# A change to a kernel

A Trainium2 kernel in raw Bass. Each change is traced through the code before it is run; then its result is given, and at the end why.

## The inputs

The reference program's inputs, by name, type and shape:

~~~text
r_dense_features: float32 [512, 128]
ids: int32 [512, 26]
tbl_0: float32 [12500, 128]
tbl_1: float32 [125000, 128]
tbl_2: float32 [12500, 128]
tbl_3: float32 [12500, 128]
tbl_4: float32 [12500, 128]
tbl_5: float32 [1250, 128]
tbl_6: float32 [1000, 128]
tbl_7: float32 [12500, 128]
tbl_8: float32 [1250, 128]
tbl_9: float32 [12500, 128]
tbl_10: float32 [1000, 128]
tbl_11: float32 [1000, 128]
tbl_12: float32 [1000, 128]
tbl_13: float32 [12500, 128]
tbl_14: float32 [1250, 128]
tbl_15: float32 [12500, 128]
tbl_16: float32 [1250, 128]
tbl_17: float32 [12500, 128]
tbl_18: float32 [1000, 128]
tbl_19: float32 [1000, 128]
tbl_20: float32 [1000, 128]
tbl_21: float32 [1000, 128]
tbl_22: float32 [1000, 128]
tbl_23: float32 [1000, 128]
tbl_24: float32 [1000, 128]
tbl_25: float32 [1000, 128]
W_top1: float32 [607, 512]
b_top1: float32 [512]
W_top2: float32 [512, 256]
b_top2: float32 [256]
W_top3: float32 [256, 1]
~~~

## The kernel

This version passes the check below.

~~~python
from contextlib import ExitStack
import concourse.bass as bass
from concourse import mybir
F32 = mybir.dt.float32
BF16 = mybir.dt.bfloat16
I32 = mybir.dt.int32
I16 = mybir.dt.int16
ALU = mybir.AluOpType
ACT = mybir.ActivationFunctionType
P = 128
BATCH = 512
EMB = 128
TABLES = 26
FEATS = TABLES + 1
SLOTS = 32
TILES = BATCH // P
QUADS = P // SLOTS
GROUPS = P // QUADS
PICKED = 8
GATHERED = TABLES - PICKED
PICK_ROWS = 1000
EMB_TILES = 3
COL_RING = 4
RING = 3
CHUNKS = 8
PR = PICK_ROWS // CHUNKS
PR16 = PR // 16 * 16
TURN = 4
TURNS = [(f, min(f + TURN, GATHERED + 1)) for f in range(0, GATHERED + 1, TURN)]
NT = len(TURNS)
RB = 3
BLOCKS = FEATS // RB
BLOCK_LEN = [FEATS - 1 - RB * k for k in range(BLOCKS)]
BLOCK_AT = [RB * sum(BLOCK_LEN[:k]) for k in range(BLOCKS)]
PAIRS = BLOCK_AT[-1] + RB * BLOCK_LEN[-1]
KC = -(-PAIRS // P)
H1 = 512
H2 = 256
N1 = H1 // P
N2 = H2 // P
GRAM_HALF = GROUPS // 2
PICK_TURNS = [0, 1, 2, 3, 4, 5, 7, 8]
TILE_TURNS = [
    {"gram0": 10, "gram1": 10, "rows": 11, "cols": 12, "layer1": 12, "layer2": 12},
    {"gram0": 12, "gram1": 13, "rows": 14, "cols": 15, "layer1": 15, "layer2": 15},
    {"gram0": 15, "gram1": 16, "rows": 17, "cols": 18, "layer1": 19, "layer2": 19},
    {"gram0": 20, "gram1": 20, "rows": 20, "cols": 20, "layer1": 20, "layer2": 20},
]
def dlrm_program(nc, dense, ids_rows, ids_cols, tables, w1, w2, small, out):
    with ExitStack() as ctx:
        def sb(name, shape, dt):
            return ctx.enter_context(nc.sbuf_tensor(name, shape, dt))
        def bank(name):
            return ctx.enter_context(nc.psum_tensor(name, [P, 512], F32))
        def sem(name):
            return ctx.enter_context(nc.semaphore(name))
        row_ids = sb("row_ids", [P, TILES, TABLES], I32)
        col_ids = sb("col_ids", [P, COL_RING, BATCH], I32)
        col_ids16 = sb("col_ids16", [P, COL_RING, BATCH], I16)
        chunk_row = sb("chunk_row", [P, CHUNKS], I32)
        chunk_rows = sb("chunk_rows", [P, CHUNKS, BATCH], I16)
        dense_sb = sb("dense_sb", [P, TILES, EMB], F32)
        emb = sb("emb", [P, EMB_TILES, GATHERED, EMB], F32)
        embT = sb("embT", [P, BATCH, SLOTS], F32)
        denseT = sb("denseT", [P, BATCH], F32)
        ident = sb("ident", [P, P], F32)
        ones = sb("ones", [P, P], F32)
        table = sb("table", [P, RING, CHUNKS, EMB], F32)
        rest = sb("rest", [P, 2, CHUNKS, EMB], F32)
        last_part = sb("last_part", [P, 2, CHUNKS, EMB], BF16)
        one_hot = sb("one_hot", [P, 2, CHUNKS, BATCH], BF16)
        dots = sb("dots", [P, 2, FEATS, GROUPS], F32)
        pairs = sb("pairs", [GROUPS, 2, QUADS, KC * P], F32)
        pairsT = sb("pairsT", [P, KC, P], F32)
        w1_sb = sb("w1_sb", [P, KC + 2, H1], F32)
        w1_dense = sb("w1_dense", [P, H1], F32)
        w2_sb = sb("w2_sb", [P, N1, H2], F32)
        small_sb = sb("small_sb", [P, N1 + N2 + N2], F32)
        h1 = sb("h1", [P, N1, P], F32)
        h2 = sb("h2", [P, N2, P], F32)
        y_sb = sb("y_sb", [1, BATCH], F32)
        b1 = small_sb[:, 0:N1]
        b2 = small_sb[:, N1:N1 + N2]
        w3 = small_sb[:, N1 + N2:N1 + 2 * N2]
        turn_ps = [bank("turn_ps0"), bank("turn_ps1")]
        pick_ps = [bank("pick_ps0"), bank("pick_ps1")]
        gram_ps = [bank("gram_ps0"), bank("gram_ps1")]
        row_ps = [bank("row_ps0"), bank("row_ps1")]
        layer1_ps = pick_ps
        y_ps = pick_ps[0]
        cols_ps = row_ps[0]
        layer2_ps = [row_ps[1], row_ps[0]]
        row_ids_in = sem("row_ids_in")
        col_ids_in = [sem(f"col_ids_in{j}") for j in range(PICKED)]
        dense_in = sem("dense_in")
        weights_in = sem("weights_in")
        table_in = [sem(f"table_in{j}") for j in range(PICKED)]
        rows_in = [[sem(f"rows_in{t}_{k}") for k in range(NT)] for t in range(TILES)]
        out_stored = sem("out_stored")
        ones_set = sem("ones_set")
        ident_set = sem("ident_set")
        chunk_row_set = sem("chunk_row_set")
        chunk_rows_set = sem("chunk_rows_set")
        ids16_set = sem("ids16_set")
        pads_set = sem("pads_set")
        w1_dense_set = sem("w1_dense_set")
        rest_set = sem("rest_set")
        parts_set = sem("parts_set")
        one_hot_set = sem("one_hot_set")
        picked = sem("picked")
        picked_out = sem("picked_out")
        turned = sem("turned")
        turned_out = sem("turned_out")
        gram_done = sem("gram_done")
        gram_out = sem("gram_out")
        rows_done = sem("rows_done")
        rows_out = [sem("rows_out_dve"), sem("rows_out_act")]
        cols_done = sem("cols_done")
        cols_out = sem("cols_out")
        layer1_done = sem("layer1_done")
        layer1_out = [sem("layer1_out_act"), sem("layer1_out_dve")]
        layer2_done = sem("layer2_done")
        layer2_out = [sem("layer2_out_act"), sem("layer2_out_dve")]
        y_done = sem("y_done")
        y_out = sem("y_out")
        even_blocks = (BLOCKS + 1) // 2
        odd_blocks = BLOCKS // 2
        def blocks_out(t, k):
            return t * (even_blocks if k % 2 == 0 else odd_blocks) + k // 2 + 1
        def row_block_views(t, k):
            n, at = BLOCK_LEN[k], BLOCK_AT[k]
            src = row_ps[k % 2][0:GROUPS, 0:RB * P].rearrange("p (r q f) -> p r q f", r=RB, q=QUADS)
            dst = pairs[:, t % 2, :, at:at + RB * n].rearrange("p q (r c) -> p r q c", r=RB)
            return dst, src[:, :, :, FEATS - n:FEATS]
        def upper_half(x):
            return x.bitcast(BF16).rearrange("p c (d e) -> p c d e", e=2)[:, :, :, 1]
        block = ctx.enter_context(nc.Block())
        @block.sync
        def _(sp):
            sp.dma_start(row_ids[:], ids_rows).then_inc(row_ids_in, 16)
            for j in range(PICKED):
                if j >= RING:
                    sp.wait_ge(picked, j - RING + 1)
                if j >= COL_RING:
                    sp.wait_ge(ids16_set, j - COL_RING + 1)
                sp.dma_start(col_ids[:, j % COL_RING], ids_cols[:, j]).then_inc(col_ids_in[j], 16)
                rows = tables[GATHERED + j].rearrange("(p c) d -> p c d", c=CHUNKS)
                sp.dma_start(table[0:PR16, j % RING], rows[0:PR16]).then_inc(table_in[j], 16)
                sp.dma_start(table[PR16:PR, j % RING], rows[PR16:PR]).then_inc(table_in[j], 16)
                if j == 0:
                    sp.dma_start(dense_sb[:], dense).then_inc(dense_in, 16)
                if j == RING - 1:
                    sp.dma_start(w1_sb[:], w1).then_inc(weights_in, 16)
                    sp.dma_start(w2_sb[:], w2).then_inc(weights_in, 16)
                    sp.dma_start(small_sb[:], small).then_inc(weights_in, 16)
            sp.wait_ge(y_out, TILES)
            sp.dma_start(out, y_sb[:]).then_inc(out_stored, 16)
            sp.wait_ge(out_stored, 16)
        @block.gpsimd
        def _(pool):
            nc.gpsimd.iota(chunk_row[:], [[1, CHUNKS]], base=0, channel_multiplier=CHUNKS).then_inc(chunk_row_set, 1)
            pool.wait_ge(ones_set, 1)
            nc.gpsimd.affine_select(out=ident[:], in_=ones[:], compare_op=ALU.is_equal, fill=0.0, base=0,
                                    pattern=[[-1, P]], channel_multiplier=1).then_inc(ident_set, 1)
            pool.wait_ge(row_ids_in, 16)
            for t in range(TILES):
                for k, (f0, f1) in enumerate(TURNS):
                    if t >= EMB_TILES:
                        pool.wait_ge(turned, (t - EMB_TILES) * NT + k + 1)
                    for f in range(max(f0, 1), f1):
                        pool.indirect_dma_start(
                            emb[:, t % EMB_TILES, f - 1], None, tables[f - 1],
                            bass.IndirectOffsetOnAxis(ap=row_ids[:, t, f - 1:f], axis=0)).then_inc(rows_in[t][k], 16)
        @block.tensor
        def _(pe):
            turns_made = 0
            def turn_until(n):
                nonlocal turns_made
                while turns_made < n:
                    x = turns_made
                    t, k = x // NT, x % NT
                    f0, f1 = TURNS[k]
                    if x == 0:
                        pe.wait_ge(ident_set, 1)
                        pe.wait_ge(dense_in, 16)
                    pe.wait_ge(rows_in[t][k], 16 * (f1 - max(f0, 1)))
                    if x >= 2:
                        pe.wait_ge(turned_out, x - 1)
                    for f in range(f0, f1):
                        rows = dense_sb[:, t] if f == 0 else emb[:, t % EMB_TILES, f - 1]
                        mm = pe.transpose(turn_ps[x % 2][:, (f - f0) * P:(f - f0 + 1) * P], rows, ident[:])
                    mm.then_inc(turned, 1)
                    turns_made += 1
            for j in range(PICKED):
                turn_until(PICK_TURNS[j])
                pe.wait_ge(table_in[j], 32)
                pe.wait_ge(one_hot_set, j + 1)
                if j >= 2:
                    pe.wait_ge(picked_out, j - 1)
                parts = [upper_half(table[0:PR, j % RING]), upper_half(rest[0:PR, j % 2]), last_part[0:PR, j % 2]]
                for n, part in enumerate(parts):
                    if n == 1:
                        pe.wait_ge(parts_set, j + 1)
                    for c in range(CHUNKS):
                        mm = pe.matmul(pick_ps[j % 2][:], part[:, c], one_hot[0:PR, j % 2, c],
                                       start=(n == 0 and c == 0), stop=(n == 2 and c == CHUNKS - 1))
                mm.then_inc(picked, 1)
            for t in range(TILES):
                due = TILE_TURNS[t]
                for half in range(2):
                    turn_until(due[f"gram{half}"])
                    if half == 0:
                        pe.wait_ge(turned_out, (t + 1) * NT)
                        if t == 0:
                            pe.wait_ge(picked_out, PICKED)
                            pe.wait_ge(pads_set, 2)
                    if t >= 1:
                        pe.wait_ge(gram_out, 2 * (t - 1) + half + 1)
                    for g in range(GRAM_HALF):
                        for q in range(QUADS):
                            b = t * P + q * GROUPS + half * GRAM_HALF + g
                            mm = pe.matmul(gram_ps[half][q * SLOTS:(q + 1) * SLOTS, g * FEATS:(g + 1) * FEATS],
                                           embT[:, b, :], embT[:, b, 0:FEATS], start=True, stop=True,
                                           tile_position=(0, q * SLOTS))
                    mm.then_inc(gram_done, 1)
                turn_until(due["rows"])
                pe.wait_ge(gram_out, 2 * (t + 1))
                if t >= 1:
                    pe.wait_ge(y_out, t)
                for k in range(BLOCKS):
                    if k >= 2:
                        pe.wait_ge(rows_out[k % 2], blocks_out(t, k - 2))
                    for r in range(RB):
                        mm = pe.transpose(row_ps[k % 2][0:GROUPS, r * P:(r + 1) * P],
                                          dots[:, t % 2, RB * k + r, :], ident[:])
                    mm.then_inc(rows_done, 1)
                turn_until(due["cols"])
                pe.wait_ge(rows_out[0], blocks_out(t, BLOCKS - 1))
                pe.wait_ge(rows_out[1], blocks_out(t, BLOCKS - 2))
                if t == 0:
                    pe.wait_ge(pads_set, 3)
                for c in range(KC):
                    for q in range(QUADS):
                        at = c * P + q * GROUPS
                        mm = pe.transpose(cols_ps[:, at:at + GROUPS], pairs[:, t % 2, q, c * P:(c + 1) * P],
                                          ident[0:GROUPS, 0:GROUPS])
                mm.then_inc(cols_done, 1)
                turn_until(due["layer1"])
                if t == 0:
                    pe.wait_ge(w1_dense_set, 1)
                if t >= 1:
                    pe.wait_ge(y_out, t)
                for n in range(N1):
                    dst = layer1_ps[n // 2][:, (n % 2) * P:(n % 2 + 1) * P]
                    pe.matmul(dst, w1_dense[:, n * P:(n + 1) * P], denseT[:, t * P:(t + 1) * P], start=True, stop=False)
                    if n == 0:
                        pe.wait_ge(cols_out, t + 1)
                    for c in range(KC):
                        mm = pe.matmul(dst, w1_sb[:, 2 + c, n * P:(n + 1) * P], pairsT[:, c],
                                       start=False, stop=(c == KC - 1))
                    if n % 2 == 1:
                        mm.then_inc(layer1_done, 1)
                turn_until(due["layer2"])
                for n in range(N2):
                    for c in range(N1):
                        if n == 0 and c % 2 == 0:
                            pe.wait_ge(layer1_out[c // 2], 2 * (t + 1))
                        mm = pe.matmul(layer2_ps[n][:, 0:P], w2_sb[:, c, n * P:(n + 1) * P], h1[:, c],
                                       start=(c == 0), stop=(c == N1 - 1))
                    mm.then_inc(layer2_done, 1)
                for c in range(N2):
                    pe.wait_ge(layer2_out[c], t + 1)
                    mm = pe.matmul(y_ps[0:1, 0:P], w3[:, c:c + 1], h2[:, c], start=(c == 0), stop=(c == N2 - 1))
                mm.then_inc(y_done, 1)
        @block.scalar
        def _(act):
            turns_out = 0
            def turn_until(n):
                nonlocal turns_out
                while turns_out < n:
                    x = turns_out
                    t, k = x // NT, x % NT
                    f0, f1 = TURNS[k]
                    src = turn_ps[x % 2][:, 0:(f1 - f0) * P].rearrange("p (f b) -> p f b", f=f1 - f0)
                    act.wait_ge(turned, x + 1)
                    if f0 == 0:
                        nc.scalar.copy(denseT[:, t * P:(t + 1) * P], src[:, 0])
                    nc.scalar.copy(embT[:, t * P:(t + 1) * P, f0:f1].rearrange("p b f -> p f b"),
                                   src).then_inc(turned_out, 1)
                    turns_out += 1
            act.wait_ge(chunk_row_set, 1)
            nc.scalar.copy(chunk_rows[:], chunk_row[:].rearrange("p (c o) -> p c o", o=1)
                           .to_broadcast([P, CHUNKS, BATCH])).then_inc(chunk_rows_set, 1)
            def narrow_ids(j):
                act.wait_ge(col_ids_in[j], 16)
                if j >= COL_RING:
                    act.wait_ge(one_hot_set, j - COL_RING + 1)
                nc.scalar.copy(col_ids16[:, j % COL_RING], col_ids[:, j % COL_RING]).then_inc(ids16_set, 1)
            for j in range(COL_RING):
                narrow_ids(j)
            for j in range(PICKED):
                turn_until(PICK_TURNS[j])
                act.wait_ge(picked, j + 1)
                nc.scalar.copy(embT[:, :, GATHERED + 1 + j], pick_ps[j % 2][:]).then_inc(picked_out, 1)
                if j + COL_RING < PICKED:
                    narrow_ids(j + COL_RING)
            for t in range(TILES):
                due = TILE_TURNS[t]
                turn_until(due["gram0"])
                turn_until(due["gram1"])
                turn_until(due["rows"])
                if t >= 2:
                    act.wait_ge(cols_done, t - 1)
                for k in range(1, BLOCKS, 2):
                    act.wait_ge(rows_done, t * BLOCKS + k + 1)
                    dst, src = row_block_views(t, k)
                    nc.scalar.copy(dst, src).then_inc(rows_out[1], 1)
                turn_until(due["cols"])
                turn_until(due["layer1"])
                if t == 0:
                    act.wait_ge(weights_in, 48)
                act.wait_ge(layer1_done, 2 * t + 1)
                if t >= 1:
                    act.wait_ge(layer2_done, 2 * t)
                for n in range(2):
                    nc.scalar.activation(h1[:, n], layer1_ps[0][:, n * P:(n + 1) * P], ACT.Relu,
                                         bias=b1[:, n:n + 1]).then_inc(layer1_out[0], 1)
                turn_until(due["layer2"])
                act.wait_ge(layer2_done, 2 * t + 1)
                if t >= 1:
                    act.wait_ge(y_done, t)
                nc.scalar.activation(h2[:, 0], layer2_ps[0][:, 0:P], ACT.Relu,
                                     bias=b2[:, 0:1]).then_inc(layer2_out[0], 1)
        @block.vector
        def _(dve):
            nc.vector.memset(ones[:], 1.0).then_inc(ones_set, 1)
            nc.vector.memset(embT[:, 0:BATCH // 2, FEATS:SLOTS], 0.0).then_inc(pads_set, 1)
            nc.vector.memset(embT[:, BATCH // 2:BATCH, FEATS:SLOTS], 0.0).then_inc(pads_set, 1)
            nc.vector.memset(pairs[:, :, :, PAIRS:KC * P], 0.0).then_inc(pads_set, 1)
            for j in range(PICKED):
                dve.wait_ge(table_in[j], 32)
                if j >= 2:
                    dve.wait_ge(picked, j - 1)
                whole = table[0:PR, j % RING]
                nc.vector.tensor_tensor(rest[0:PR, j % 2], whole, upper_half(whole), ALU.subtract).then_inc(rest_set, 1)
                if j == 0:
                    dve.wait_ge(chunk_rows_set, 1)
                dve.wait_ge(ids16_set, j + 1)
                nc.vector.tensor_tensor(one_hot[0:PR, j % 2], chunk_rows[0:PR],
                                        col_ids16[0:PR, j % COL_RING:j % COL_RING + 1].to_broadcast([PR, CHUNKS, BATCH]),
                                        ALU.is_equal).then_inc(one_hot_set, 1)
                dve.wait_ge(rest_set, j + 1)
                left = rest[0:PR, j % 2]
                nc.vector.tensor_tensor(last_part[0:PR, j % 2], left, upper_half(left), ALU.subtract).then_inc(parts_set, 1)
            dve.wait_ge(weights_in, 48)
            nc.vector.tensor_tensor(w1_dense[:], w1_sb[:, 0], w1_sb[:, 1], ALU.add).then_inc(w1_dense_set, 1)
            for t in range(TILES):
                for half in range(2):
                    dve.wait_ge(gram_done, 2 * t + half + 1)
                    if t >= 2:
                        dve.wait_ge(rows_done, (t - 1) * BLOCKS)
                    src = gram_ps[half][:, 0:GRAM_HALF * FEATS].rearrange("p (g f) -> p g f", f=FEATS)
                    dst = dots[:, t % 2, :, half * GRAM_HALF:(half + 1) * GRAM_HALF].rearrange("p f g -> p g f")
                    nc.vector.tensor_copy(dst, src).then_inc(gram_out, 1)
                if t >= 2:
                    dve.wait_ge(cols_done, t - 1)
                for k in range(0, BLOCKS, 2):
                    dve.wait_ge(rows_done, t * BLOCKS + k + 1)
                    dst, src = row_block_views(t, k)
                    nc.vector.tensor_copy(dst, src).then_inc(rows_out[0], 1)
                dve.wait_ge(cols_done, t + 1)
                if t >= 1:
                    dve.wait_ge(layer1_done, 2 * t)
                nc.vector.tensor_copy(pairsT[:].rearrange("p c b -> p (c b)"), cols_ps[:, 0:KC * P]).then_inc(cols_out, 1)
                dve.wait_ge(layer1_done, 2 * (t + 1))
                for n in range(2, N1):
                    nc.vector.tensor_scalar(h1[:, n], layer1_ps[1][:, (n - 2) * P:(n - 1) * P], b1[:, n:n + 1], 0.0,
                                            ALU.add, ALU.max).then_inc(layer1_out[1], 1)
                dve.wait_ge(layer2_done, 2 * (t + 1))
                nc.vector.tensor_scalar(h2[:, 1], layer2_ps[1][:, 0:P], b2[:, 1:2], 0.0,
                                        ALU.add, ALU.max).then_inc(layer2_out[1], 1)
                dve.wait_ge(y_done, t + 1)
                nc.vector.tensor_copy(y_sb[0:1, t * P:(t + 1) * P], y_ps[0:1, 0:P]).then_inc(y_out, 1)
def kernel(**inputs):
    import numpy as np
    import concourse.bacc as bacc
    from concourse.bass_utils import run_bass_kernel_spmd
    nc = bacc.Bacc("TRN2", target_bir_lowering=False, num_devices=1)
    arrays = {}
    def dram(name, array):
        array = np.ascontiguousarray(array)
        arrays[name] = array
        return nc.dram_tensor(name, array.shape, mybir.dt.from_np(array.dtype), kind="ExternalInput").ap()
    ids = np.asarray(inputs["ids"])
    ids_rows = dram("ids_rows", ids.reshape(TILES, P, TABLES).transpose(1, 0, 2))
    ids_cols = dram("ids_cols", ids[:, GATHERED:].T.reshape(1, PICKED, BATCH)).to_broadcast([P, PICKED, BATCH])
    dense = dram("dense", inputs["r_dense_features"]).rearrange("(t p) d -> p t d", p=P)
    tables = [dram(f"tbl_{i}", inputs[f"tbl_{i}"]) for i in range(TABLES)]
    w_in = np.asarray(inputs["W_top1"])
    w_rows = np.zeros(((KC + 2) * P, H1), w_in.dtype)
    n_pairs = FEATS * (FEATS - 1) // 2
    w_rows[0:P] = w_in[0:EMB]
    w_rows[P:2 * P] = w_in[EMB + n_pairs:]
    at = EMB
    for i in range(FEATS - 1):
        k, r = i // RB, i % RB
        to = 2 * P + BLOCK_AT[k] + r * BLOCK_LEN[k] + r
        n = FEATS - 1 - i
        w_rows[to:to + n] = w_in[at:at + n]
        at += n
    w1 = dram("w1", w_rows.reshape(KC + 2, P, H1).transpose(1, 0, 2))
    w2 = dram("w2", np.asarray(inputs["W_top2"]).reshape(N1, P, H2).transpose(1, 0, 2))
    small = dram("small", np.concatenate([
        np.asarray(inputs["b_top1"]).reshape(N1, P).T,
        np.asarray(inputs["b_top2"]).reshape(N2, P).T,
        np.asarray(inputs["W_top3"]).reshape(N2, P).T], axis=1))
    y = nc.dram_tensor("y", (1, BATCH), F32, kind="ExternalOutput").ap()
    dlrm_program(nc, dense, ids_rows, ids_cols, tables, w1, w2, small, y)
    result = run_bass_kernel_spmd(nc, [arrays], core_ids=[0])
    return result.results[0]["y"].reshape(BATCH, 1)
~~~

## The check

Each version is built for the chip and then run in the instruction-level simulator with its race detector on. The run must end, and the outputs must be finite and agree with the reference within bounds. A version can fail by a data race, a semaphore race, a deadlock, NaN or inf, wrong values, a read of memory that it has not written, or a refusal by the build. The simulator fills memory that was never written with NaN and refuses most reads of bytes that still belong to an earlier tile.

## Change 1, to the kernel above

~~~diff
--- before.py
+++ after.py
@@ -23,28 +23,30 @@
 COL_RING = 4
 RING = 3
 CHUNKS = 8
+HOT_CHUNKS = CHUNKS // 2
 PR = PICK_ROWS // CHUNKS
 PR16 = PR // 16 * 16
 TURN = 4
 TURNS = [(f, min(f + TURN, GATHERED + 1)) for f in range(0, GATHERED + 1, TURN)]
 NT = len(TURNS)
-RB = 3
-BLOCKS = FEATS // RB
-BLOCK_LEN = [FEATS - 1 - RB * k for k in range(BLOCKS)]
-BLOCK_AT = [RB * sum(BLOCK_LEN[:k]) for k in range(BLOCKS)]
-PAIRS = BLOCK_AT[-1] + RB * BLOCK_LEN[-1]
+PAIR_AT = [i * FEATS - i * (i + 1) // 2 - i for i in range(FEATS)]
+PAIRS = FEATS * (FEATS - 1) // 2
 KC = -(-PAIRS // P)
+KLAST = PAIRS - (KC - 1) * P
+QROWS = P // GROUPS
+WEIGHT_LOADS = 6
 H1 = 512
 H2 = 256
 N1 = H1 // P
 N2 = H2 // P
 GRAM_HALF = GROUPS // 2
 PICK_TURNS = [0, 1, 2, 3, 4, 5, 7, 8]
+GRAM0_TURNS = 10
 TILE_TURNS = [
-    {"gram0": 10, "gram1": 10, "rows": 11, "cols": 12, "layer1": 12, "layer2": 12},
-    {"gram0": 12, "gram1": 13, "rows": 14, "cols": 15, "layer1": 15, "layer2": 15},
-    {"gram0": 15, "gram1": 16, "rows": 17, "cols": 18, "layer1": 19, "layer2": 19},
-    {"gram0": 20, "gram1": 20, "rows": 20, "cols": 20, "layer1": 20, "layer2": 20},
+    {"rows": 10, "cols": 10, "layer1": 11, "layer2": 12},
+    {"rows": 12, "cols": 13, "layer1": 14, "layer2": 15},
+    {"rows": 20, "cols": 20, "layer1": 20, "layer2": 20},
+    {"rows": 20, "cols": 20, "layer1": 20, "layer2": 20},
 ]
 def dlrm_program(nc, dense, ids_rows, ids_cols, tables, w1, w2, small, out):
     with ExitStack() as ctx:
@@ -70,7 +72,7 @@
         last_part = sb("last_part", [P, 2, CHUNKS, EMB], BF16)
         one_hot = sb("one_hot", [P, 2, CHUNKS, BATCH], BF16)
         dots = sb("dots", [P, 2, FEATS, GROUPS], F32)
-        pairs = sb("pairs", [GROUPS, 2, QUADS, KC * P], F32)
+        pairs = sb("pairs", [GROUPS, 2, QUADS, PAIRS], F32)
         pairsT = sb("pairsT", [P, KC, P], F32)
         w1_sb = sb("w1_sb", [P, KC + 2, H1], F32)
         w1_dense = sb("w1_dense", [P, H1], F32)
@@ -88,7 +90,6 @@
         row_ps = [bank("row_ps0"), bank("row_ps1")]
         layer1_ps = pick_ps
         y_ps = pick_ps[0]
-        cols_ps = row_ps[0]
         layer2_ps = [row_ps[1], row_ps[0]]
         row_ids_in = sem("row_ids_in")
         col_ids_in = [sem(f"col_ids_in{j}") for j in range(PICKED)]
@@ -100,9 +101,9 @@
         ones_set = sem("ones_set")
         ident_set = sem("ident_set")
         chunk_row_set = sem("chunk_row_set")
-        chunk_rows_set = sem("chunk_rows_set")
+        chunk_rows_set = [sem("chunk_rows_set_act"), sem("chunk_rows_set_dve")]
         ids16_set = sem("ids16_set")
-        pads_set = sem("pads_set")
+        pads_set = [sem("pads_set_dve"), sem("pads_set_pool")]
         w1_dense_set = sem("w1_dense_set")
         rest_set = sem("rest_set")
         parts_set = sem("parts_set")
@@ -116,22 +117,23 @@
         rows_done = sem("rows_done")
         rows_out = [sem("rows_out_dve"), sem("rows_out_act")]
         cols_done = sem("cols_done")
-        cols_out = sem("cols_out")
+        cols_out = [sem("cols_out_dve"), sem("cols_out_act")]
         layer1_done = sem("layer1_done")
         layer1_out = [sem("layer1_out_act"), sem("layer1_out_dve")]
         layer2_done = sem("layer2_done")
         layer2_out = [sem("layer2_out_act"), sem("layer2_out_dve")]
         y_done = sem("y_done")
         y_out = sem("y_out")
-        even_blocks = (BLOCKS + 1) // 2
-        odd_blocks = BLOCKS // 2
-        def blocks_out(t, k):
-            return t * (even_blocks if k % 2 == 0 else odd_blocks) + k // 2 + 1
-        def row_block_views(t, k):
-            n, at = BLOCK_LEN[k], BLOCK_AT[k]
-            src = row_ps[k % 2][0:GROUPS, 0:RB * P].rearrange("p (r q f) -> p r q f", r=RB, q=QUADS)
-            dst = pairs[:, t % 2, :, at:at + RB * n].rearrange("p q (r c) -> p r q c", r=RB)
-            return dst, src[:, :, :, FEATS - n:FEATS]
+        def row_views(t, i):
+            part, at = i % QROWS * GROUPS, i // QROWS % QUADS * P
+            src = row_ps[i // (QROWS * QUADS)][part:part + GROUPS, at:at + P].rearrange("p (q f) -> p q f", q=QUADS)
+            return pairs[:, t % 2, :, PAIR_AT[i]:PAIR_AT[i] + FEATS - 1 - i], src[:, :, i + 1:FEATS]
+        bank0_rows = QROWS * QUADS
+        def row_share(engine, b):
+            rows = range(bank0_rows) if b == 0 else range(bank0_rows, FEATS - 1)
+            return [i for i in rows if i % QROWS // 2 == engine]
+        def chunk_row_at(c):
+            return chunk_row[:, c:c + HOT_CHUNKS].rearrange("p (c o) -> p c o", o=1).to_broadcast([P, HOT_CHUNKS, BATCH])
         def upper_half(x):
             return x.bitcast(BF16).rearrange("p c (d e) -> p c d e", e=2)[:, :, :, 1]
         block = ctx.enter_context(nc.Block())
@@ -150,8 +152,12 @@
                 if j == 0:
                     sp.dma_start(dense_sb[:], dense).then_inc(dense_in, 16)
                 if j == RING - 1:
-                    sp.dma_start(w1_sb[:], w1).then_inc(weights_in, 16)
-                    sp.dma_start(w2_sb[:], w2).then_inc(weights_in, 16)
+                    sp.dma_start(w1_sb[:, 0], w1[0:EMB]).then_inc(weights_in, 16)
+                    sp.dma_start(w1_sb[:, 1], w1[EMB + PAIRS:]).then_inc(weights_in, 16)
+                    sp.dma_start(w1_sb[:, 2:KC + 1], w1[EMB:EMB + (KC - 1) * P].rearrange("(c p) n -> p c n", p=P))\
+                        .then_inc(weights_in, 16)
+                    sp.dma_start(w1_sb[0:KLAST, KC + 1], w1[EMB + (KC - 1) * P:EMB + PAIRS]).then_inc(weights_in, 16)
+                    sp.dma_start(w2_sb[:], w2.rearrange("(c p) n -> p c n", p=P)).then_inc(weights_in, 16)
                     sp.dma_start(small_sb[:], small).then_inc(weights_in, 16)
             sp.wait_ge(y_out, TILES)
             sp.dma_start(out, y_sb[:]).then_inc(out_stored, 16)
@@ -162,6 +168,7 @@
             pool.wait_ge(ones_set, 1)
             nc.gpsimd.affine_select(out=ident[:], in_=ones[:], compare_op=ALU.is_equal, fill=0.0, base=0,
                                     pattern=[[-1, P]], channel_multiplier=1).then_inc(ident_set, 1)
+            nc.gpsimd.memset(embT[:, BATCH // 2:BATCH, FEATS:SLOTS], 0.0).then_inc(pads_set[1], 1)
             pool.wait_ge(row_ids_in, 16)
             for t in range(TILES):
                 for k, (f0, f1) in enumerate(TURNS):
@@ -194,7 +201,6 @@
             for j in range(PICKED):
                 turn_until(PICK_TURNS[j])
                 pe.wait_ge(table_in[j], 32)
-                pe.wait_ge(one_hot_set, j + 1)
                 if j >= 2:
                     pe.wait_ge(picked_out, j - 1)
                 parts = [upper_half(table[0:PR, j % RING]), upper_half(rest[0:PR, j % 2]), last_part[0:PR, j % 2]]
@@ -202,49 +208,62 @@
                     if n == 1:
                         pe.wait_ge(parts_set, j + 1)
                     for c in range(CHUNKS):
+                        if n == 0 and c % HOT_CHUNKS == 0:
+                            pe.wait_ge(one_hot_set, CHUNKS // HOT_CHUNKS * j + c // HOT_CHUNKS + 1)
                         mm = pe.matmul(pick_ps[j % 2][:], part[:, c], one_hot[0:PR, j % 2, c],
                                        start=(n == 0 and c == 0), stop=(n == 2 and c == CHUNKS - 1))
                 mm.then_inc(picked, 1)
+            def gram(t, quarter):
+                if t >= TILES:
+                    return
+                half = quarter // 2
+                if quarter == 0:
+                    pe.wait_ge(turned_out, (t + 1) * NT)
+                    if t == 0:
+                        pe.wait_ge(picked_out, PICKED)
+                        pe.wait_ge(pads_set[0], 1)
+                        pe.wait_ge(pads_set[1], 1)
+                if t >= 1 and quarter % 2 == 0:
+                    pe.wait_ge(gram_out, 2 * (t - 1) + half + 1)
+                for g in range(quarter * GROUPS // 4, (quarter + 1) * GROUPS // 4):
+                    at = g % GRAM_HALF * FEATS
+                    for q in range(QUADS):
+                        b = t * P + q * GROUPS + g
+                        mm = pe.matmul(gram_ps[half][q * SLOTS:(q + 1) * SLOTS, at:at + FEATS],
+                                       embT[:, b, :], embT[:, b, 0:FEATS], start=True, stop=True,
+                                       tile_position=(0, q * SLOTS))
+                if quarter % 2 == 1:
+                    mm.then_inc(gram_done, 1)
+            turn_until(GRAM0_TURNS)
+            for quarter in range(4):
+                gram(0, quarter)
             for t in range(TILES):
                 due = TILE_TURNS[t]
-                for half in range(2):
-                    turn_until(due[f"gram{half}"])
-                    if half == 0:
-                        pe.wait_ge(turned_out, (t + 1) * NT)
-                        if t == 0:
-                            pe.wait_ge(picked_out, PICKED)
-                            pe.wait_ge(pads_set, 2)
-                    if t >= 1:
-                        pe.wait_ge(gram_out, 2 * (t - 1) + half + 1)
-                    for g in range(GRAM_HALF):
-                        for q in range(QUADS):
-                            b = t * P + q * GROUPS + half * GRAM_HALF + g
-                            mm = pe.matmul(gram_ps[half][q * SLOTS:(q + 1) * SLOTS, g * FEATS:(g + 1) * FEATS],
-                                           embT[:, b, :], embT[:, b, 0:FEATS], start=True, stop=True,
-                                           tile_position=(0, q * SLOTS))
-                    mm.then_inc(gram_done, 1)
                 turn_until(due["rows"])
                 pe.wait_ge(gram_out, 2 * (t + 1))
                 if t >= 1:
                     pe.wait_ge(y_out, t)
-                for k in range(BLOCKS):
-                    if k >= 2:
-                        pe.wait_ge(rows_out[k % 2], blocks_out(t, k - 2))
-                    for r in range(RB):
-                        mm = pe.transpose(row_ps[k % 2][0:GROUPS, r * P:(r + 1) * P],
-                                          dots[:, t % 2, RB * k + r, :], ident[:])
-                    mm.then_inc(rows_done, 1)
+                for i in range(0, FEATS, QROWS):
+                    rows = dots[:, t % 2, i:min(i + QROWS, FEATS)].rearrange("p r g -> p (r g)")
+                    at = i // QROWS % QUADS * P
+                    mm = pe.transpose(row_ps[i // bank0_rows][0:rows.shape[1], at:at + P], rows, ident[:])
+                    if i + QROWS == bank0_rows:
+                        mm.then_inc(rows_done, 1)
+                mm.then_inc(rows_done, 1)
+                gram(t + 1, 0)
                 turn_until(due["cols"])
-                pe.wait_ge(rows_out[0], blocks_out(t, BLOCKS - 1))
-                pe.wait_ge(rows_out[1], blocks_out(t, BLOCKS - 2))
-                if t == 0:
-                    pe.wait_ge(pads_set, 3)
+                pe.wait_ge(rows_out[0], t + 1)
+                pe.wait_ge(rows_out[1], t + 1)
                 for c in range(KC):
+                    n = P if c < KC - 1 else KLAST
                     for q in range(QUADS):
-                        at = c * P + q * GROUPS
-                        mm = pe.transpose(cols_ps[:, at:at + GROUPS], pairs[:, t % 2, q, c * P:(c + 1) * P],
-                                          ident[0:GROUPS, 0:GROUPS])
+                        at = c % 2 * P + q * GROUPS
+                        mm = pe.transpose(row_ps[c // 2][0:n, at:at + GROUPS],
+                                          pairs[:, t % 2, q, c * P:c * P + n], ident[0:GROUPS, 0:GROUPS])
+                    if c == 1:
+                        mm.then_inc(cols_done, 1)
                 mm.then_inc(cols_done, 1)
+                gram(t + 1, 1)
                 turn_until(due["layer1"])
                 if t == 0:
                     pe.wait_ge(w1_dense_set, 1)
@@ -254,12 +273,15 @@
                     dst = layer1_ps[n // 2][:, (n % 2) * P:(n % 2 + 1) * P]
                     pe.matmul(dst, w1_dense[:, n * P:(n + 1) * P], denseT[:, t * P:(t + 1) * P], start=True, stop=False)
                     if n == 0:
-                        pe.wait_ge(cols_out, t + 1)
+                        pe.wait_ge(cols_out[0], t + 1)
+                        pe.wait_ge(cols_out[1], t + 1)
                     for c in range(KC):
-                        mm = pe.matmul(dst, w1_sb[:, 2 + c, n * P:(n + 1) * P], pairsT[:, c],
+                        k = P if c < KC - 1 else KLAST
+                        mm = pe.matmul(dst, w1_sb[0:k, 2 + c, n * P:(n + 1) * P], pairsT[0:k, c],
                                        start=False, stop=(c == KC - 1))
                     if n % 2 == 1:
                         mm.then_inc(layer1_done, 1)
+                gram(t + 1, 2)
                 turn_until(due["layer2"])
                 for n in range(N2):
                     for c in range(N1):
@@ -268,6 +290,7 @@
                         mm = pe.matmul(layer2_ps[n][:, 0:P], w2_sb[:, c, n * P:(n + 1) * P], h1[:, c],
                                        start=(c == 0), stop=(c == N1 - 1))
                     mm.then_inc(layer2_done, 1)
+                gram(t + 1, 3)
                 for c in range(N2):
                     pe.wait_ge(layer2_out[c], t + 1)
                     mm = pe.matmul(y_ps[0:1, 0:P], w3[:, c:c + 1], h2[:, c], start=(c == 0), stop=(c == N2 - 1))
@@ -289,12 +312,11 @@
                                    src).then_inc(turned_out, 1)
                     turns_out += 1
             act.wait_ge(chunk_row_set, 1)
-            nc.scalar.copy(chunk_rows[:], chunk_row[:].rearrange("p (c o) -> p c o", o=1)
-                           .to_broadcast([P, CHUNKS, BATCH])).then_inc(chunk_rows_set, 1)
+            nc.scalar.copy(chunk_rows[:, 0:HOT_CHUNKS], chunk_row_at(0)).then_inc(chunk_rows_set[0], 1)
             def narrow_ids(j):
                 act.wait_ge(col_ids_in[j], 16)
                 if j >= COL_RING:
-                    act.wait_ge(one_hot_set, j - COL_RING + 1)
+                    act.wait_ge(one_hot_set, CHUNKS // HOT_CHUNKS * (j - COL_RING + 1))
                 nc.scalar.copy(col_ids16[:, j % COL_RING], col_ids[:, j % COL_RING]).then_inc(ids16_set, 1)
             for j in range(COL_RING):
                 narrow_ids(j)
@@ -304,21 +326,26 @@
                 nc.scalar.copy(embT[:, :, GATHERED + 1 + j], pick_ps[j % 2][:]).then_inc(picked_out, 1)
                 if j + COL_RING < PICKED:
                     narrow_ids(j + COL_RING)
+            turn_until(GRAM0_TURNS)
             for t in range(TILES):
                 due = TILE_TURNS[t]
-                turn_until(due["gram0"])
-                turn_until(due["gram1"])
                 turn_until(due["rows"])
                 if t >= 2:
-                    act.wait_ge(cols_done, t - 1)
-                for k in range(1, BLOCKS, 2):
-                    act.wait_ge(rows_done, t * BLOCKS + k + 1)
-                    dst, src = row_block_views(t, k)
-                    nc.scalar.copy(dst, src).then_inc(rows_out[1], 1)
+                    act.wait_ge(cols_done, 2 * (t - 1))
+                for b in range(2):
+                    act.wait_ge(rows_done, 2 * t + b + 1)
+                    for i in row_share(1, b):
+                        dst, src = row_views(t, i)
+                        last = nc.scalar.copy(dst, src)
+                last.then_inc(rows_out[1], 1)
                 turn_until(due["cols"])
+                act.wait_ge(cols_done, 2 * (t + 1))
+                if t >= 1:
+                    act.wait_ge(layer1_done, 2 * t)
+                nc.scalar.copy(pairsT[0:KLAST, KC - 1], row_ps[1][0:KLAST, 0:P]).then_inc(cols_out[1], 1)
                 turn_until(due["layer1"])
                 if t == 0:
-                    act.wait_ge(weights_in, 48)
+                    act.wait_ge(weights_in, 16 * WEIGHT_LOADS)
                 act.wait_ge(layer1_done, 2 * t + 1)
                 if t >= 1:
                     act.wait_ge(layer2_done, 2 * t)
@@ -334,51 +361,67 @@
         @block.vector
         def _(dve):
             nc.vector.memset(ones[:], 1.0).then_inc(ones_set, 1)
-            nc.vector.memset(embT[:, 0:BATCH // 2, FEATS:SLOTS], 0.0).then_inc(pads_set, 1)
-            nc.vector.memset(embT[:, BATCH // 2:BATCH, FEATS:SLOTS], 0.0).then_inc(pads_set, 1)
-            nc.vector.memset(pairs[:, :, :, PAIRS:KC * P], 0.0).then_inc(pads_set, 1)
+            nc.vector.memset(embT[:, 0:BATCH // 2, FEATS:SLOTS], 0.0).then_inc(pads_set[0], 1)
+            dve.wait_ge(chunk_row_set, 1)
+            nc.vector.tensor_copy(chunk_rows[:, HOT_CHUNKS:CHUNKS], chunk_row_at(HOT_CHUNKS)).then_inc(chunk_rows_set[1], 1)
             for j in range(PICKED):
-                dve.wait_ge(table_in[j], 32)
                 if j >= 2:
                     dve.wait_ge(picked, j - 1)
+                if j == 0:
+                    dve.wait_ge(chunk_rows_set[0], 1)
+                    dve.wait_ge(chunk_rows_set[1], 1)
+                dve.wait_ge(ids16_set, j + 1)
+                for c in range(0, CHUNKS, HOT_CHUNKS):
+                    nc.vector.tensor_tensor(one_hot[0:PR, j % 2, c:c + HOT_CHUNKS], chunk_rows[0:PR, c:c + HOT_CHUNKS],
+                                            col_ids16[0:PR, j % COL_RING:j % COL_RING + 1]
+                                            .to_broadcast([PR, HOT_CHUNKS, BATCH]),
+                                            ALU.is_equal).then_inc(one_hot_set, 1)
+                dve.wait_ge(table_in[j], 32)
                 whole = table[0:PR, j % RING]
                 nc.vector.tensor_tensor(rest[0:PR, j % 2], whole, upper_half(whole), ALU.subtract).then_inc(rest_set, 1)
-                if j == 0:
-                    dve.wait_ge(chunk_rows_set, 1)
-                dve.wait_ge(ids16_set, j + 1)
-                nc.vector.tensor_tensor(one_hot[0:PR, j % 2], chunk_rows[0:PR],
-                                        col_ids16[0:PR, j % COL_RING:j % COL_RING + 1].to_broadcast([PR, CHUNKS, BATCH]),
-                                        ALU.is_equal).then_inc(one_hot_set, 1)
                 dve.wait_ge(rest_set, j + 1)
                 left = rest[0:PR, j % 2]
                 nc.vector.tensor_tensor(last_part[0:PR, j % 2], left, upper_half(left), ALU.subtract).then_inc(parts_set, 1)
-            dve.wait_ge(weights_in, 48)
+            dve.wait_ge(weights_in, 16 * WEIGHT_LOADS)
             nc.vector.tensor_tensor(w1_dense[:], w1_sb[:, 0], w1_sb[:, 1], ALU.add).then_inc(w1_dense_set, 1)
+            def gram_half_out(t, half):
+                if t >= TILES:
+                    return
+                dve.wait_ge(gram_done, 2 * t + half + 1)
+                if t >= 2:
+                    dve.wait_ge(rows_done, 2 * (t - 1))
+                src = gram_ps[half][:, 0:GRAM_HALF * FEATS].rearrange("p (g f) -> p g f", f=FEATS)
+                dst = dots[:, t % 2, :, half * GRAM_HALF:(half + 1) * GRAM_HALF].rearrange("p f g -> p g f")
+                nc.vector.tensor_copy(dst, src).then_inc(gram_out, 1)
+            gram_half_out(0, 0)
+            gram_half_out(0, 1)
             for t in range(TILES):
-                for half in range(2):
-                    dve.wait_ge(gram_done, 2 * t + half + 1)
-                    if t >= 2:
-                        dve.wait_ge(rows_done, (t - 1) * BLOCKS)
-                    src = gram_ps[half][:, 0:GRAM_HALF * FEATS].rearrange("p (g f) -> p g f", f=FEATS)
-                    dst = dots[:, t % 2, :, half * GRAM_HALF:(half + 1) * GRAM_HALF].rearrange("p f g -> p g f")
-                    nc.vector.tensor_copy(dst, src).then_inc(gram_out, 1)
                 if t >= 2:
-                    dve.wait_ge(cols_done, t - 1)
-                for k in range(0, BLOCKS, 2):
-                    dve.wait_ge(rows_done, t * BLOCKS + k + 1)
-                    dst, src = row_block_views(t, k)
-                    nc.vector.tensor_copy(dst, src).then_inc(rows_out[0], 1)
-                dve.wait_ge(cols_done, t + 1)
+                    dve.wait_ge(cols_done, 2 * (t - 1))
+                for b in range(2):
+                    dve.wait_ge(rows_done, 2 * t + b + 1)
+                    for i in row_share(0, b):
+                        dst, src = row_views(t, i)
+                        last = nc.vector.tensor_copy(dst, src)
+                last.then_inc(rows_out[0], 1)
+                dve.wait_ge(cols_done, 2 * t + 1)
                 if t >= 1:
                     dve.wait_ge(layer1_done, 2 * t)
-                nc.vector.tensor_copy(pairsT[:].rearrange("p c b -> p (c b)"), cols_ps[:, 0:KC * P]).then_inc(cols_out, 1)
+                nc.vector.tensor_copy(pairsT[:, 0:2].rearrange("p c b -> p (c b)"),
+                                      row_ps[0][:, 0:2 * P]).then_inc(cols_out[0], 1)
+                gram_half_out(t + 1, 0)
                 dve.wait_ge(layer1_done, 2 * (t + 1))
+                if t >= 1:
+                    dve.wait_ge(layer2_done, 2 * t)
                 for n in range(2, N1):
                     nc.vector.tensor_scalar(h1[:, n], layer1_ps[1][:, (n - 2) * P:(n - 1) * P], b1[:, n:n + 1], 0.0,
                                             ALU.add, ALU.max).then_inc(layer1_out[1], 1)
                 dve.wait_ge(layer2_done, 2 * (t + 1))
+                if t >= 1:
+                    dve.wait_ge(y_done, t)
                 nc.vector.tensor_scalar(h2[:, 1], layer2_ps[1][:, 0:P], b2[:, 1:2], 0.0,
                                         ALU.add, ALU.max).then_inc(layer2_out[1], 1)
+                gram_half_out(t + 1, 1)
                 dve.wait_ge(y_done, t + 1)
                 nc.vector.tensor_copy(y_sb[0:1, t * P:(t + 1) * P], y_ps[0:1, 0:P]).then_inc(y_out, 1)
 def kernel(**inputs):
@@ -396,20 +439,8 @@
     ids_cols = dram("ids_cols", ids[:, GATHERED:].T.reshape(1, PICKED, BATCH)).to_broadcast([P, PICKED, BATCH])
     dense = dram("dense", inputs["r_dense_features"]).rearrange("(t p) d -> p t d", p=P)
     tables = [dram(f"tbl_{i}", inputs[f"tbl_{i}"]) for i in range(TABLES)]
-    w_in = np.asarray(inputs["W_top1"])
-    w_rows = np.zeros(((KC + 2) * P, H1), w_in.dtype)
-    n_pairs = FEATS * (FEATS - 1) // 2
-    w_rows[0:P] = w_in[0:EMB]
-    w_rows[P:2 * P] = w_in[EMB + n_pairs:]
-    at = EMB
-    for i in range(FEATS - 1):
-        k, r = i // RB, i % RB
-        to = 2 * P + BLOCK_AT[k] + r * BLOCK_LEN[k] + r
-        n = FEATS - 1 - i
-        w_rows[to:to + n] = w_in[at:at + n]
-        at += n
-    w1 = dram("w1", w_rows.reshape(KC + 2, P, H1).transpose(1, 0, 2))
-    w2 = dram("w2", np.asarray(inputs["W_top2"]).reshape(N1, P, H2).transpose(1, 0, 2))
+    w1 = dram("w1", inputs["W_top1"])
+    w2 = dram("w2", inputs["W_top2"])
     small = dram("small", np.concatenate([
         np.asarray(inputs["b_top1"]).reshape(N1, P).T,
         np.asarray(inputs["b_top2"]).reshape(N2, P).T,
~~~

### Trace

1. The diff, in order.
   - Constants: `HOT_CHUNKS`=4, new `PAIR_AT`, `PAIRS`=351, `KLAST`, `QROWS`=4, `WEIGHT_LOADS`=6, and new `TILE_TURNS` without gram entries.
   - Buffers: `pairs` shrinks from `KC * P` to `PAIRS` columns; `cols_ps` goes.
   - Semaphores: `chunk_rows_set`, `pads_set` and `cols_out` become pairs of semaphores.
   - Helpers: `row_views` and `row_share` replace the block views.
   - SP: six weight loads, five of them straight from the unpermuted `w1` and `w2`. Pool: one `embT` pad memset.
   - PE: one-hot waits per half; `gram(t, quarter)` interleaved with the previous tile; row transposes of four features each; column transposes over `row_ps[0]` and `row_ps[1]`; short last chunk in layer 1.
   - ACT and DVE: split chunk rows, row shares, split `pairsT` copies, `gram_half_out`.
   - Host: weights handed over as they are.

2. Weight shapes. `PAIRS` = 27*26/2 = 351, `KC` = 3, `KLAST` = 95. `w1` has 128+351+128 = 607 rows. Slices are rows 0:128, 479:607, 128:384 (two chunks into slots 2 and 3) and 384:479 (95 rows into slot 4). The loads number 4 for w1, 1 for w2 and 1 for small: 6, and both waits ask for 96. Partitions 95..127 of slot 4 are unwritten, but layer 1 reads `[0:k]` with k=95. This holds.

3. One-hot halves. Each j gives two increments. PE waits 2j+1 before c=0 and 2j+2 before c=4. At j=0 the values are 1 and 2, and at j=7 they are 15 and 16. `narrow_ids(4)` waits for 2, meaning both halves of j=0 have read slot 0; `narrow_ids(7)` waits for 8. DVE rewrites `one_hot` slot j%2 after `picked` ≥ j-1. DVE waits for both chunk-row semaphores before its first comparison. Closed.

4. Pads. DVE zeroes the first 256 batches and Pool the last 256, columns 27..31. ACT writes only columns 0..26 of `embT`. PE waits for both semaphores before the first gram. Pool touches SBUF only. Closed.

5. Could ACT and DVE collide in a row bank? `row_share` gives `i % 4 // 2`: DVE takes i%4 of 0 and 1, PSUM partitions 0..63; ACT takes 2 and 3, partitions 64..127. The Trainium skill's PSUM page states that accesses to different 32-partition quadrants of one bank run clean. PE meanwhile writes the other bank, `row_ps[1]`, after the first `rows_done`. The PSUM side is safe.

6. Is the SBUF destination of those copies disjoint too? `row_views` writes `pairs[:, t % 2, :, PAIR_AT[i]:PAIR_AT[i] + FEATS - 1 - i]`, with `PAIR_AT = i * FEATS - i * (i + 1) // 2 - i`.
   - i=0: start 0, length 26, columns 0..25.
   - i=1: 27-1-1 = 25, length 25, columns 25..49.
   - i=2: 54-3-2 = 49, length 24, columns 49..72.
   - i=3: 81-6-3 = 72, length 23, columns 72..94.
   - i=4: 108-10-4 = 94, length 22, columns 94..115.
   - i=25: 675-325-25 = 325, length 1, column 325.

   Each row starts on the last column of the one before. A packed layout needs starts 0, 26, 51 and so on, the running sum of the lengths.

7. Who writes the shared columns? Column 49 is the last of i=1 (DVE) and the first of i=2 (ACT). Column 94 is the last of i=3 (ACT) and the first of i=4 (DVE). All are on partitions 0..31, slot 0, every q. At t=0 both engines wait only `rows_done` ≥ 1 before their bank-0 copies. `rows_out` is incremented only after the whole share, and neither ACT nor DVE waits on the other's `rows_out`. DVE's i=1 copy and ACT's i=2 copy therefore write the same bytes with no edge between them. The engines run separate instruction streams, so this is an unordered write against write on every schedule.

8. What follows in the same tile? The rows end at column 325, so columns 326..350 of `pairs` are never written; the old memset of the pad is gone and covered only columns from 351. The c=2 transpose reads `pairs[..., 256:351]`, 25 unwritten columns per q. That read comes after `rows_out[0]` and `rows_out[1]` reach 1, hence after the colliding writes. The pair order would also no longer match the weight rows.

9. The interleaved grams. `gram(t + 1, 0)` waits `turned_out` ≥ (t+2)*NT, NT=5. At t=0 it needs 10, and `rows` due is 10: met. At t=1 it needs 15, while PE's `turn_until(due["rows"])` has issued only 12 turns, and `turn_until(due["cols"])` comes after the gram. ACT cannot raise `turned_out` past 12 without `turned` 13. PE would stand there for ever in tile 1. At t=2 the due value is 20 and the need is 20. So a hang exists as well, one tile after the collision.

10. Column and layer reuse, briefly. PE's column transposes wait for both `rows_out`. DVE copies `row_ps[0]` after `cols_done` 2t+1, and ACT copies `row_ps[1]` after 2t+2. Layer 1 waits for both `cols_out` before PE later overwrites these banks in layer 2. `h1` halves are guarded by `layer2_done`. Nothing earlier than step 7 appears.

11. Ranking. The overlapping ACT and DVE writes to `pairs` occur in tile 0 on every schedule. The read of unwritten columns follows them in tile 0, and the PE hang follows in tile 1. The forecast is a data race in `pairs` reported first, with the unwritten read next in likelihood.

Verdict before the run: it fails with a data race (chance of passing: 2 in 100).

### Result

The version produced NaN or inf.

~~~text
NonfiniteError: row_ps1 has 3200 nan elements, 26.31578947368421%
~~~

## Trying a fix

Step 8 found this: 3200 of `row_ps1` is 25 unwritten pair columns times 128, and 26.31578947368421% makes the region 95 by 128. `PAIR_AT` must be packed, which also ends step 7's overlap. Step 9's hang is mended by 15 turns before tile 1's gram.

~~~diff
--- before.py
+++ after.py
@@ -30,5 +30,5 @@
 TURNS = [(f, min(f + TURN, GATHERED + 1)) for f in range(0, GATHERED + 1, TURN)]
 NT = len(TURNS)
-PAIR_AT = [i * FEATS - i * (i + 1) // 2 - i for i in range(FEATS)]
+PAIR_AT = [i * FEATS - i * (i + 1) // 2 for i in range(FEATS)]
 PAIRS = FEATS * (FEATS - 1) // 2
 KC = -(-PAIRS // P)
@@ -45,5 +45,5 @@
 TILE_TURNS = [
     {"rows": 10, "cols": 10, "layer1": 11, "layer2": 12},
-    {"rows": 12, "cols": 13, "layer1": 14, "layer2": 15},
+    {"rows": 15, "cols": 15, "layer1": 15, "layer2": 15},
     {"rows": 20, "cols": 20, "layer1": 20, "layer2": 20},
     {"rows": 20, "cols": 20, "layer1": 20, "layer2": 20},
~~~

Starts become 0, 26, 51 up to 350, so the rows are disjoint, fill columns 0..350 and match the weight order. PE and ACT share `TILE_TURNS`, so both make turns 13 to 15 before `gram(2, 0)` waits for them; tile 2's gathers wait on no turn. The remaining risk is a fault in tiles 1 to 3, which the failing run may never have reached. The counts recomputed there close, so a pass is likely. Chance of passing: 90 in 100.

The patched version passed the check.

The pass confirms the two hunks together; neither was run alone, the failing run never showed the hang, and the patched version was not run on a chip. By the code both faults are cured. Turns 13 to 15 now precede tile 1's row transposes, so their spread over `"cols"`, `"layer1"` and `"layer2"` is given up. Larger tile 0 entries could issue some of these turns earlier.

## Why change 1 failed

The deciding rule, that memory never written holds NaN, comes from the stated check. Before the change, `BLOCK_AT` was a running sum of the block lengths, so no two blocks overlapped, and a memset zeroed the columns from `PAIRS` up.

For the hang the rule is that a wait passes only if the increments it counts do not lie behind it. Before the change, `turn_until(due["gram0"])` stood ahead of the `turned_out` wait, with 15 for tile 2.

By the code a chip would be harmed too (not run): in tile 0 it would multiply stale bytes and misplaced pairs, some of them overwritten, by the weights, and in tile 1 it would hang.

The trace in hindsight. Step 11 went wrong. It ranked a data race in `pairs` as reported first because the writes come earlier in the tile, without any rule on which finding the checker reports first. Steps 6 and 8 already held the unwritten columns, and the check's statement on such memory pointed to NaN carried through the transpose. Step 11 instead put an unwritten read second.

The overlap in step 7 stands by the code, though the message reports no race.

Step 8 also misstated the old memset. The old `PAIRS` was 3 × 126 = 378, so the memset covered columns 378 to 383, not those from 351.

Step 9's hang stands by the code; no run showed it. The patched version has 15 turns at tile 1's `"rows"`, so it lacks that fault.

To carry over. When a packed layout gets a new closed-form offset, compute the first starts and the last start plus its length against the total. If columns stay unwritten and a PE transpose reads them in this simulator, expect its NaN fill to surface downstream.
